# A change to a kernel

A Trainium2 kernel in raw Bass. Each change is traced through the code before it is run; then its result is given, and at the end why.

## The inputs

The reference program's inputs, by name, type and shape:

~~~text
x: float32 [32, 256, 128]
adj: float32 [32, 256, 256]
L0_gnn_w_se: float32 [3, 128]
L0_gnn_b_se: float32 [3]
L0_gnn_conv1_w: float32 [128, 128, 1]
L0_gnn_bn1_g: float32 [128]
L0_gnn_bn1_b: float32 [128]
L0_gnn_bn1_m: float32 [128]
L0_gnn_bn1_v: float32 [128]
L0_gnn_conv2_w: float32 [128, 128, 17]
L0_gnn_bn2_g: float32 [128]
L0_gnn_bn2_b: float32 [128]
L0_gnn_bn2_m: float32 [128]
L0_gnn_bn2_v: float32 [128]
L0_gnn_w_msg: float32 [128, 128]
L0_gnn_b_msg: float32 [128]
L0_gnn_w_ih: float32 [384, 256]
L0_gnn_b_ih: float32 [384]
L0_gnn_w_hh: float32 [384, 128]
L0_gnn_b_hh: float32 [384]
L0_ffn_gate_w: float32 [128, 16]
L0_ffn_gate_b: float32 [16]
L0_ffn_w1: float32 [16, 128, 256]
L0_ffn_w2: float32 [16, 128, 256]
L0_ffn_w3: float32 [16, 256, 128]
L1_gnn_W_t: float32 [128, 128]
L1_gnn_b_t: float32 [128]
L1_gnn_W_h: float32 [128, 128]
L1_gnn_theta: float32 [128, 128]
L1_ffn_gate_w: float32 [128, 8]
L1_ffn_gate_b: float32 [8]
L1_ffn_w1: float32 [8, 128, 512]
L1_ffn_b1: float32 [8, 512]
L1_ffn_w2: float32 [8, 512, 128]
L1_ffn_b2: float32 [8, 128]
L2_gnn_W_rel: float32 [128, 128]
L2_gnn_b_rel: float32 [128]
L2_gnn_W_root: float32 [128, 128]
L2_gnn_ln_gamma: float32 [128]
L2_gnn_ln_beta: float32 [128]
L2_ffn_W_fx: float32 [512, 128]
L2_ffn_b_fx: float32 [512]
L2_ffn_W_x: float32 [512, 128]
L2_ffn_b_x: float32 [512]
L2_ffn_W_slice: float32 [64, 64]
L2_ffn_b_slice: float32 [64]
L2_ffn_temperature: float32 [1, 8, 1, 1]
L2_ffn_hy_in_w: float32 [1168, 512]
L2_ffn_hy_conv_w: float32 [640, 3]
L2_ffn_hy_conv_b: float32 [640]
L2_ffn_hy_dt_bias: float32 [8]
L2_ffn_hy_A_log: float32 [8]
L2_ffn_hy_D: float32 [8]
L2_ffn_hy_fcD_w: float32 [8, 512]
L2_ffn_hy_norm_w: float32 [512]
L2_ffn_hy_out_w: float32 [512, 512]
L2_ffn_out_w: float32 [128, 512]
L2_ffn_out_b: float32 [128]
L3_gnn_Wq: float32 [128, 128]
L3_gnn_Wk: float32 [128, 128]
L3_gnn_Wv: float32 [128, 128]
L3_gnn_Wo: float32 [128, 128]
L3_gnn_bo: float32 [128]
L3_ffn_ln1_w: float32 [128]
L3_ffn_ln2_w: float32 [128]
L3_ffn_wq: float32 [128, 128]
L3_ffn_wk: float32 [64, 128]
L3_ffn_wv: float32 [64, 128]
L3_ffn_wo: float32 [128, 128]
L3_ffn_router_w: float32 [8, 128]
L3_ffn_w1: float32 [8, 341, 128]
L3_ffn_w2: float32 [8, 128, 341]
L3_ffn_w3: float32 [8, 341, 128]
~~~

## The kernel

This version passes the check below. Parts that the changes do not touch are left out, as marked.

~~~python
from contextlib import ExitStack
import numpy as np
import concourse.bass as bass
from concourse import mybir
F32 = mybir.dt.float32
F32R = mybir.dt.float32r
I32 = mybir.dt.int32
U32 = mybir.dt.uint32
ALU = mybir.AluOpType
ACT = mybir.ActivationFunctionType
AX = mybir.AxisListType
ds = bass.ds
P = 128
D = 128
GRAPHS, NODES = 32, 256
TILES = GRAPHS * NODES // P
TURN = 512
TT = TURN // P
TURNS = GRAPHS * NODES // TURN
# ... lines 20 to 29 left out
def then(eng, ins, sem, value):
    ins.then_inc(sem, 1)
    eng.wait_ge(sem, value)
# ... lines 33 to 36 left out
        for name, (rows, cols) in fields.items():
# ... lines 38 to 40 left out
        c, rows, cols = self.at[name]
# ... lines 42 to 44 left out
        for name, (c, rows, cols) in self.at.items():
            out[0:rows, c:c + cols] = np.reshape(arrays[name], (rows, cols))
        return out
LAYOUT = {}
# ... lines 49 to 81 left out
    for _ in range(4):
# ... lines 83 to 89 left out
        ins = v.tensor_scalar(h[:, k, :], c.src[:, t, :], c.rstd[:, ds(t, 1)], c.shift[:, ds(t, 1)],
                              ALU.mult, ALU.add)
    return ins
def finish_rows(v, c, turn, store=True):
# ... lines 94 to 105 left out
def hold(v, c, cell=1):
    v.tensor_copy(c.tick[:, cell:cell + 1], c.tick[:, 0:1])
# ... lines 108 to 110 left out
def wait_past(eng, sem, value):
    if not isinstance(value, int) or value > 0:
        eng.wait_ge(sem, value)
# ... lines 114 to 123 left out
        def sb(name, shape):
            return ctx.enter_context(nc.sbuf_tensor("g0_" + name, shape, F32))
        def sem(name):
            return c.sem("g0_" + name)
        h = sb("h", [P, TT, D])
        hT = [sb(f"hT{i}", [P, TURN]) for i in range(2)]
# ... lines 130 to 145 left out
        B = c.bank
# ... lines 147 to 153 left out
        dist_ps, exp_ready, A_ready = sem("dist_ps"), sem("exp_ready"), sem("A_ready")
# ... lines 155 to 159 left out
        outT_ready, out_ps, x_done = sem("outT_ready"), sem("out_ps"), sem("x_done")
# ... lines 161 to 296 left out
                def to_features(t):
                    pe.wait_ge(h_ready, t + 1)
                    for k in range(TT):
                        ins = pe.transpose(B[0][:, k * P:(k + 1) * P], h[:, k, :], c.ident[:])
                    ins.then_inc(hT_ps, 1)
# ... lines 302 to 392 left out
        def sb(n, shape, dt=F32):
            return ctx.enter_context(nc.sbuf_tensor(f"{name}_{n}", shape, dt))
# ... lines 395 to 407 left out
    E, B = m.count, c.bank
    with ExitStack() as ctx:
        def sb(n, shape, dt=F32):
            return ctx.enter_context(nc.sbuf_tensor(f"{name}_r_{n}", shape, dt))
        def sem(n):
            return c.sem(f"{name}_r_{n}")
        h = [sb(f"h{i}", [P, TT, D]) for i in range(2)]
        hT = [sb(f"hT{i}", [P, TURN]) for i in range(2)]
# ... lines 416 to 428 left out
                def front(t, par):
                    wait_past(v, hT_ps, t - 1)
                    wait_past(v, stored[par], 8 * (t - par))
                    normalise(v, c, t, h[par]).then_inc(h_ready, 1)
# ... lines 433 to 447 left out
                def turn(t, par, first, last):
                    a.wait_ge(hT_ps, t + 1)
                    wait_past(a, logits_ps, t - 1)
                    if "ln2" in w:
                        a.activation(hT[par][:], B[par][:], ACT.Copy, scale=w["ln2"]).then_inc(hT_ready, 1)
                    else:
                        a.activation(hT[par][:], B[par][:], ACT.Copy).then_inc(hT_ready, 1)
# ... lines 455 to 457 left out
                def to_features(t, par):
                    pe.wait_ge(h_ready, t + 1)
                    wait_past(pe, hT_ready, t - 1)
                    for k in range(TT):
                        ins = pe.transpose(B[par][:, k * P:(k + 1) * P], h[par][:, k, :], c.ident[:])
                    ins.then_inc(hT_ps, 1)
# ... lines 464 to 474 left out
def moe_slots(nc, c, name, m, w, r):
    E, B = m.count, c.bank
    N = TILES * E
    halves = [(i * 512, min(512, N - i * 512)) for i in range(-(-N // 512))]
    with ExitStack() as ctx:
        def sb(n, shape, dt=F32):
            return ctx.enter_context(nc.sbuf_tensor(f"{name}_s_{n}", shape, dt))
        def sem(n):
            return c.sem(f"{name}_s_{n}")
# ... lines 484 to 496 left out
        step, filled, upto_ready, shifted, exp_ready, chosen_ready, rank_ps = (
# ... lines 498 to 504 left out
        with nc.Block() as block:
# ... lines 506 to 526 left out
            def _(v):
# ... lines 528 to 563 left out
                now, far = 0, 1
                while far < TILES:
                    v.tensor_copy(scan[1 - now][:, 0:far, :], scan[now][:, 0:far, :])
                    done(v.tensor_tensor(scan[1 - now][:, far:, :], scan[now][:, far:, :], scan[now][:, 0:TILES - far, :], ALU.add))
                    now, far = 1 - now, far * 2
# ... lines 569 to 574 left out
                at, far = 0, 1
                while far < E:
                    v.tensor_copy(ends[1 - at][:, 0:far], ends[at][:, 0:far])
                    done(v.tensor_tensor(ends[1 - at][:, far:], ends[at][:, far:], ends[at][:, 0:E - far], ALU.add))
                    at, far = 1 - at, far * 2
# ... lines 580 to 606 left out
def moe_inverse(nc, c, name, m, w, r):
    B = c.bank
    STEPS = TT * m.top
    with ExitStack() as ctx:
        def sb(n, shape, dt=F32):
            return ctx.enter_context(nc.sbuf_tensor(f"{name}_i_{n}", shape, dt))
        def sem(n):
            return c.sem(f"{name}_i_{n}")
# ... lines 615 to 624 left out
                def turn(t, par, first, last):
                    wait_past(v, used_ps, t - 1)
                    for i in range(STEPS):
                        at, k = ds(t * TT + i % TT, 1), i // TT
                        v.tensor_scalar(lanes[par][:, i, :], w["lane_no"], r.lane[k][:, at], None, ALU.is_equal)
                        ins = v.tensor_scalar(tiles[par][:, i, :], w["tile_no"], r.tile[k][:, at], pair1[k][:, at],
                                              ALU.is_equal, ALU.mult)
                    ins.then_inc(hot_ready, 1)
# ... lines 633 to 643 left out
                def turn(t, par, first, last):
                    pe.wait_ge(hot_ready, t + 1)
                    for i in range(STEPS):
                        ins = pe.matmul(B[0][:, 0:m.tiles], lanes[par][:, i, :], tiles[par][:, i, :],
                                        start=(first and i == 0), stop=(last and i == STEPS - 1))
                    ins.then_inc(used_ps, 1)
                every_turn(pe, turn)
def moe_experts(nc, c, name, m, w, r):
    E, NCH, B = m.count, m.chunks, c.bank
    Q = 4
    QUADS = m.tiles // Q
    split = m.width > 512
    w1 = w["w1"].rearrange("p (e h) -> p e h", e=E)
    w3 = w["w3"].rearrange("p (e c d) -> p e c d", e=E, c=NCH)
    LAG_T, LAG_Y = 2, 3
    with ExitStack() as ctx:
        def sb(n, shape, dt=F32):
            return ctx.enter_context(nc.sbuf_tensor(f"{name}_e_{n}", shape, dt))
        def sem(n):
            return c.sem(f"{name}_e_{n}")
# ... lines 664 to 689 left out
        with nc.Block() as block:
            @block.gpsimd
            def _(g):
# ... lines 693 to 711 left out
                def quad(q, par, first, last):
# ... lines 713 to 721 left out
            def _(v):
# ... lines 723 to 746 left out
                def quad(q, par, first, last):
# ... lines 748 to 766 left out
            def _(a):
# ... lines 768 to 780 left out
                def quad(q, par, first, last):
# ... lines 782 to 796 left out
            def _(pe):
                def to_features(q, par):
                    pe.wait_ge(gathered[par], 8 * Q * (q - par) + 16 * Q)
                    wait_past(pe, xT_ready, q)
                    for k in range(Q):
                        ins = pe.transpose(B[0][:, k * P:(k + 1) * P], rows_in[par][:, k, :], c.ident[:])
                    ins.then_inc(xT_ps, 1)
# ... lines 804 to 835 left out
                def quad(q, par, first, last):
# ... lines 837 to 852 left out
def moe_combine(nc, c, name, m, w, r):
    with ExitStack() as ctx:
        def sb(n, shape, dt=F32):
            return ctx.enter_context(nc.sbuf_tensor(f"{name}_c_{n}", shape, dt))
        def sem(n):
            return c.sem(f"{name}_c_{n}")
# ... lines 859 to 864 left out
        with nc.Block() as block:
# ... lines 866 to 873 left out
            def _(v):
                def turn(t, par, first, last):
                    rows_ = ds(t * TT, TT)
# ... lines 877 to 898 left out
                def turn(t, par, first, last):
                    a.wait_ge(loaded[par], 8 * m.top * (t - par) + 16 * m.top)
                    for k in range(TT):
                        ins = a.activation(y[par][0][:, k, :], y[par][0][:, k, :], ACT.Copy, scale=r.gate[0][:, ds(t * TT + k, 1)])
                    ins.then_inc(weighted, 1)
                every_turn(a, turn)
LAYOUT["gnn1"] = Layout(theta=(P, D), w_t=(P, D), w_h=(P, D), b_t=(P, D))
def phase_gnn1(nc, c):
# ... lines 907 to 909 left out
    B = c.bank
    with ExitStack() as ctx:
        def sb(n, shape, dt=F32):
            return ctx.enter_context(nc.sbuf_tensor(f"g1_{n}", shape, dt))
        def sem(n):
            return c.sem(f"g1_{n}")
        h = sb("h", [P, TT, D])
        hT = [sb(f"hT{i}", [P, TURN]) for i in range(2)]
# ... lines 918 to 932 left out
        scaled, mixed, neg_ready, exp_ready = sem("scaled"), sem("mixed"), sem("neg_ready"), sem("exp_ready")
        elu_ready, x_sum = sem("elu_ready"), sem("x_sum")
        with nc.Block() as block:
# ... lines 936 to 947 left out
                def turn(t, par, first, last):
                    if not last:
                        degree_norm(t + 1, 1 - par)
                every_turn(g, turn)
            @block.vector
            def _(v):
                v.memset(one[:], 1.0).then_inc(one_ready, 1)
                def front(t, par):
# ... lines 956 to 1016 left out
            def _(pe):
                mm = pe.matmul
                def to_features(t):
                    pe.wait_ge(h_ready, t + 1)
                    wait_past(pe, hT_ready, t)
                    for k in range(TT):
                        ins = pe.transpose(B[0][:, k * P:(k + 1) * P], h[:, k, :], c.ident[:])
                    ins.then_inc(hT_ps, 1)
                def front(t, par):
# ... lines 1026 to 1056 left out
def phase_gnn2(nc, c):
# ... lines 1058 to 1060 left out
    B = c.bank
    def wide(ap):
        return ap[:, None, :].broadcast_to([P, TT, D])
    with ExitStack() as ctx:
        def sb(n, shape, dt=F32):
            return ctx.enter_context(nc.sbuf_tensor(f"g2_{n}", shape, dt))
        def sem(n):
            return c.sem(f"g2_{n}")
# ... lines 1069 to 1071 left out
        hT = [sb(f"hT{i}", [P, TURN]) for i in range(2)]
# ... lines 1073 to 1080 left out
        conv_ps, tail, x_sum = sem("conv_ps"), sem("tail"), sem("x_sum")
        with nc.Block() as block:
# ... lines 1083 to 1089 left out
            def _(g):
                def front(t, par):
                    g.wait_ge(ve2_ready, t + 1)
                    g.tensor_tensor(rstd2[:], ve2[:], c.minus_half[:, 0:TT], ALU.pow).then_inc(rstd2_ready, 1)
                    g.wait_ge(hn_ready, t + 1)
                    then(g, g.tensor_tensor(hg[:], hn[:], wide(w["gamma"]), ALU.mult), hg_ready, t + 1)
                    wait_past(g, conv_ps, t - 1)
                    g.tensor_tensor(h[par][:], hg[:], wide(w["beta"]), ALU.add).then_inc(h_ready, 1)
                front(0, 0)
                def turn(t, par, first, last):
                    if not last:
                        front(t + 1, 1 - par)
                every_turn(g, turn)
            @block.vector
            def _(v):
                def front(t, par):
# ... lines 1106 to 1134 left out
                def turn(t, par, first, last):
                    a.wait_ge(hT_ps, t + 1)
                    a.activation(hT[par][:], B[0][:], ACT.Copy).then_inc(hT_ready, 1)
                    a.wait_ge(agg_ps, t + 1)
                    a.activation(aggT[:], B[1][:], ACT.Copy).then_inc(agg_ready, 1)
# ... lines 1140 to 1166 left out
KC = IN2 // P
# ... lines 1168 to 1174 left out
def phase_ffn2(nc, c):
# ... lines 1176 to 1185 left out
    B = c.bank
    LG = (B[3], B[2])
    def heads(ap):
# ... lines 1189 to 1191 left out
    with ExitStack() as ctx:
        def sb(n, shape, dt=F32):
            return ctx.enter_context(nc.sbuf_tensor(f"f2_{n}", shape, dt))
        def sem(n):
            return c.sem(f"f2_{n}")
        h, hT, xmT = sb("h", [P, TT, D]), sb("hT", [P, TURN]), sb("xmT", [P, KC, TURN])
# ... lines 1198 to 1233 left out
        with nc.Block() as block:
# ... lines 1235 to 1250 left out
            def _(v):
# ... lines 1252 to 1268 left out
                def soft_a(t, k):
                    n = (t * TT + k) * 2
                    v.wait_ge(lg_ps, t * TT + k + 1)
                    bank, lg = LG[k % 2][:], heads(LG[k % 2][:])
# ... lines 1273 to 1282 left out
                def pooled(t, g):
# ... lines 1284 to 1286 left out
                    for a in range(2):
                        rows_ = slice(a * HD2, (a + 1) * HD2)
# ... lines 1289 to 1292 left out
                    for a in range(2):
                        rows_ = slice(a * HD2, (a + 1) * HD2)
# ... lines 1295 to 1301 left out
                def convolve(t, pad, weights, bias, out, k_range, done, n):
                    for tap in range(TAPS2 - 1, -1, -1):
                        for k in k_range:
                            src = pad[:, k, :, tap:tap + SL]
# ... lines 1306 to 1405 left out
            def _(a):
# ... lines 1407 to 1427 left out
                def tail_o(t):
                    a.wait_ge(ot_ps, t + 1)
                    for hh in range(2):
                        rows_ = slice(hh * HD2, (hh + 1) * HD2)
# ... lines 1432 to 1438 left out
                def turn(t, par, first, last):
# ... lines 1440 to 1445 left out
                    a.activation(xpad[:, :, :, TAPS2 - 1:], B[5][:].rearrange("p (k a s) -> p k a s", k=KC, a=2), ACT.Copy).then_inc(xpad_ready, 1)
                    a.wait_ge(bcd_ps, t + 1)
                    a.activation(bcpad[:, :, :, TAPS2 - 1:], B[6][0:NS2, 0:2 * P].rearrange("p (k a s) -> p k a s", k=2, a=2), ACT.Copy)
                    a.activation(dtr[:], B[6][:, 2 * P:2 * P + 2 * HEADS2], ACT.Copy).then_inc(bcd_ready, 1)
# ... lines 1450 to 1466 left out
                    a.activation(xtok[:], B[5][:], ACT.Copy).then_inc(xtok_ready, 1)
# ... lines 1468 to 1486 left out
                    a.activation(tx[:], yg[:], ACT.Square, accum_out=ms[:]).then_inc(ms_ready, 1)
# ... lines 1488 to 1495 left out
            def _(pe):
                mm = pe.matmul
                def to_features(t):
                    pe.wait_ge(h_ready, t + 1)
                    wait_past(pe, swT_ready, t * TT - TT)
                    for k in range(TT):
                        ins = pe.transpose(B[0][:, k * P:(k + 1) * P], h[:, k, :], c.ident[:])
                    ins.then_inc(hT_ps, 1)
                def fx_piece(t, k):
                    pe.wait_ge(hT_ready, t + 1)
                    wait_past(pe, fx_ready, t * TT + k)
                    mm(B[1][:], hT[:, k * P:(k + 1) * P], w["w_fx"], start=True, stop=True).then_inc(fx_ps, 1)
                def xm_piece(t, j):
                    wait_past(pe, xm_ready, t * KC + j)
                    mm(B[2][:], w["w_x"][:, j * P:(j + 1) * P], hT[:], start=True, stop=True).then_inc(xm_ps, 1)
# ... lines 1511 to 1547 left out
                def tail_fin(t):
# ... lines 1549 to 1553 left out
                    ins.then_inc(fin_ps, 1)
# ... lines 1555 to 1561 left out
                def turn(t, par, first, last):
                    more = not last
                    pe.wait_ge(fx_ready, t * TT + TT)
                    wait_past(pe, x_sum, t - 1)
# ... lines 1566 to 1653 left out
                        lg_piece(t + 1, 3)
                    swT_piece(t, par, 3, None)
                every_turn(pe, turn)
                tail_y(TURNS - 1, None)
                tail_o(TURNS - 1, None)
# ... lines 1659 to 1667 stand in the diff
    w = {n: L.view(W, n) for n in L.at}
    B = c.bank
# ... lines 1670 to 1693 stand in the diff
        def sem(n):
# ... lines 1695 to 1726 stand in the diff
                do(t, u - lag)
            elif not first:
                do(t - 1, u - lag + U)
        with nc.Block() as block:
            @block.sync
            def _(sp):
                if not causal:
                    def load(t, par, first, last):
                        if not first:
                            wait_past(sp, low_ready, (t - 1) * U)
# ... lines 1737 to 1739 left out
            def _(g):
                def front(t, par):
                    if causal:
                        g.wait_ge(ve2_ready, t + 1)
                        g.tensor_tensor(rs2[:], ve2[:], c.minus_half[:, 0:TT], ALU.pow).then_inc(rs2_ready, 1)
                    else:
                        g.wait_ge(log_ready, t + 1)
                        g.tensor_tensor(nla[par][:], nla[par][:], minus1[:, 0:1, None].broadcast_to([P, 4, NODES]),
                                        ALU.mult).then_inc(nla_ready, 1)
                if not causal:
                    g.memset(minus1[:], -1.0).then_inc(minus1_ready, 1)
                    g.wait_ge(minus1_ready, 1)
                front(0, 0)
                def turn(t, par, first, last):
                    if not last:
                        front(t + 1, 1 - par)
                every_turn(g, turn)
            @block.vector
            def _(v):
                if not causal:
                    v.memset(tiny[:], 1e-6)
                    v.memset(vv[0][:, :, :, HD_G:], 0.0)
                    v.memset(vv[1][:, :, :, HD_G:], 0.0).then_inc(fill, 1)
                def front_n(t, par):
# ... lines 1764 to 1778 left out
                    then(v, ins, rms, t * 3 + 3)
                    mean_square(v, ve2, mv2, rms2, t, ve2_ready)
                def front_h(t, par):
                    v.wait_ge(rs2_ready, t + 1)
                    wait_past(v, hT_ps, t)
# ... lines 1784 to 1808 stand in the diff
                        other = w["far"][:, c0:c0 + keys] if causal else nla[par][:, 2 * g + qt, :]
# ... lines 1810 to 1828 stand in the diff
                    rows_ = ds(t * TT, TT)
                    if causal:
                        then(v, v.tensor_tensor(c.xs[:], tiles4(FIN[:]), c.X1[:, rows_, :], ALU.add), x_sum, t + 1)
                        v.tensor_tensor(c.X[:, rows_, :], c.X[:, rows_, :], c.xs[:], ALU.add)
                        v.tensor_scalar(c.X1[:, rows_, :], c.xs[:], 1.0, None, ALU.mult)
# ... lines 1834 to 1836 left out
                        then(v, v.tensor_tensor(c.xs[:], c.xs[:], w["bo"][:, None, :].broadcast_to([P, TT, D]), ALU.add), x_done, t + 1)
                        finish_rows(v, c, t)
                front_n(0, 0)
                if causal:
                    front_h(0, 0)
# ... lines 1842 to 1858 stand in the diff
                            tail(t - 1, 1 - par, u)
                        if not last:
                            if u == AT["front_n"]:
                                front_n(t + 1, 1 - par)
# ... lines 1863 to 1874 left out
            def _(a):
                def log_adj(t, par):
                    a.wait_ge(adj_ready[par], 8 * (t - par) + 16)
                    a.activation(nla[par][:], nla[par][:], ACT.Ln, bias=tiny[:]).then_inc(log_ready, 1)
                def evac_hT(t, par):
                    a.wait_ge(hT_ps, t + 1)
                    if causal:
# ... lines 1882 to 1890 stand in the diff
                def evac_v(t, par):
                    a.wait_ge(v_ps, t + 1)
                    width = VW if causal else HD_G
# ... lines 1894 to 1911 stand in the diff
                if not causal:
                    a.wait_ge(fill, 1)
# ... lines 1914 to 1948 stand in the diff
                        wait_past(pe, x_sum, t - 2)
                    else:
                        wait_past(pe, onT_ready, t - 1)
                    for k in range(TT):
                        ins = pe.transpose(HT[:, k * P:(k + 1) * P], h[:, k, :], c.ident[:])
                    ins.then_inc(hT_ps, 1)
                def q_proj(t):
                    pe.wait_ge(hT_ready, t + 1)
                    wait_past(pe, v_ready, t)
                    if not causal:
                        wait_past(pe, x_sum, t - 1)
# ... lines 1960 to 1962 left out
                    ins.then_inc(q_ps, 1)
                def k_proj(t):
                    if causal:
                        pe.wait_ge(q_ready, t + 1)
                        mm(B[1][:], w["wk"], hT[:], start=True, stop=True)
                        ins = mm(B[0][:], w["wk_rot"], hT[:], start=True, stop=True)
                    else:
# ... lines 1970 to 1993 stand in the diff
                    wait_past(pe, pt_ready, n)
                    for qt, kt, col in BLOCKS:
# ... lines 1996 to 2034 stand in the diff
                    if u == AT["onT"]:
                        pe.wait_ge(on_ready, t + 1)
                        for k in range(TT):
                            ins = pe.transpose(ONT[:, k * P:(k + 1) * P], on[:, k, :], c.ident[:])
                        ins.then_inc(onT_ps, 1)
                    if u == AT["final"]:
                        pe.wait_ge(onT_ready, t + 1)
# ... lines 2042 to 2076 stand in the diff
          "ffn2": phase_ffn2,
          "gnn3": lambda nc, c: phase_attention(nc, c, "gnn3"), "att3": lambda nc, c: phase_attention(nc, c, "att3")}
PHASES.update({n: (lambda nc, c, n=n: phase_moe(nc, c, n)) for n in MOE})
def program(nc, dram, order):
    with ExitStack() as ctx:
# ... lines 2082 to 2084 left out
        def sb(name, shape, dt=F32):
            return ctx.enter_context(nc.sbuf_tensor(name, shape, dt))
        c.sem = lambda name: ctx.enter_context(nc.semaphore(name))
# ... lines 2088 to 2102 left out
        c.bank = [ctx.enter_context(nc.psum_tensor(f"bank{i}", [P, 512], F32)) for i in range(8)]
        c.dma_sem = {(name, n, i): c.sem(f"{name}_{n}{i}") for name in MOE for n in ("gathered", "scattered") for i in range(2)}
        c.w_ready = {n: c.sem("w_ready_" + n) for n in order}
# ... lines 2106 to 2114 left out
        with nc.Block() as block:
            @block.sync
            def _(sp):
                sp.dma_start(c.block[order[0]], dram[order[0]]).then_inc(c.w_ready[order[0]], 16)
# ... lines 2119 to 2142 left out
                def sem(n):
                    used.append(phase.enter_context(nc.semaphore(n)))
                    return used[-1]
# ... lines 2146 to 2159 left out
def rows(a):
# ... lines 2161 to 2163 left out
    return dict(order=rows(m.count - np.arange(m.count)), tile_no=rows(np.arange(m.tiles)), lane_no=rows(np.arange(P)),
                token1=lane + P * np.arange(TILES) + 1, spare1=2 * TOKENS + lane + P * np.arange(m.tiles) + 1)
def layout_arrays(inp):
# ... lines 2167 to 2178 left out
        first = np.concatenate([a["w1"], a["w2"]], 2) if m.gated else a["w1"]
# ... lines 2180 to 2196 left out
    out["ffn2"] = dict(
        w_fx=a["W_fx"].T, b_fx=rows(a["b_fx"]), w_x=a["W_x"].T, b_x=a["b_x"].reshape(KC, P).T, w_slice=diagonal,
        b_slice=rows(np.tile(a["b_slice"], HEADS2)), temp=rows(a["temperature"]), in_w=chunks(a["hy_in_w"].T),
        conv_x=chunks(conv[:IN2]), convb_x=cb[:IN2].reshape(KC, P).T,
        conv_bc=conv[IN2:].reshape(2, NS2, TAPS2).transpose(1, 0, 2), convb_bc=cb[IN2:].reshape(2, NS2).T,
        dt_bias=rows(np.tile(a["hy_dt_bias"], 2)), a_log=rows(np.tile(a["hy_A_log"], 2)), skip=rows(a["hy_D"]),
        fcd=chunks(a["hy_fcD_w"].T), norm_w=rows(a["hy_norm_w"]), hy_out=chunks(a["hy_out_w"].T),
        out_w=chunks(a["out_w"].T), out_b=rows(a["out_b"]),
# ... lines 2205 to 2211 stand in the diff
    d = np.arange(P) % HD_A
    turned = np.arange(P) // HD_A * HD_A + (d + HD_A // 2) % HD_A
    kv = np.arange(P) // HD_A // 2 * HD_A + d
    angle = np.outer(1.0 / 10000.0 ** (np.arange(0, HD_A, 2, dtype=np.float32) / HD_A),
                     np.arange(NODES, dtype=np.float32))[d % (HD_A // 2)]
    q, k_ = np.arange(P)[:, None], np.arange(NODES)[None, :]
    far = np.concatenate([k_[:, :P] > q, k_ > q + P], 1) * np.float32(1e30)
# ... lines 2219 to 2225 stand in the diff
    first = np.concatenate([a["w1"], a["w3"]], 1)
    out["ffn3"] = dict(ln2=a["ln2_w"], gate_w=a["router_w"].T, w1=first.transpose(2, 0, 1),
                       w3=second.reshape(m.count, m.chunks, P, D).transpose(2, 0, 1, 3), **moe_numbers(m))
    return {n: LAYOUT[n].pack(out[n]) for n in out}
ORDER = ["gnn0", "ffn0", "gnn1", "ffn1", "gnn2", "ffn2", "gnn3", "att3", "ffn3"]
# ... lines 2231 to 2244 left out
~~~

## The check

Each version is built for the chip and then run in the instruction-level simulator with its race detector on. The run must end, and the outputs must be finite and agree with the reference within bounds. A version can fail by a data race, a semaphore race, a deadlock, NaN or inf, wrong values, a read of memory that it has not written, or a refusal by the build. The simulator fills memory that was never written with NaN and refuses most reads of bytes that still belong to an earlier tile.

## Change 1, to the kernel above

~~~diff
--- before.py
+++ after.py
@@ -1659,9 +1659,9 @@
                 tail_p(TURNS - 1, None)
                 tail_fin(TURNS - 1)
 HD_G, HD_A = 16, 32
-LAYOUT["gnn3"] = Layout(wq=(P, D), wk=(P, D), wv=(P, D), qmask=(P, 8), wo=(P, D), bo=(P, D))
+LAYOUT["gnn3"] = Layout(wq=(P, D), wk=(P, D), wv=(P, D), qmask=(P, 2), wo=(P, D), bo=(P, D))
 LAYOUT["att3"] = Layout(ln1=(P, 1), wq=(P, D), wq_rot=(P, D), wk=(P, D), wk_rot=(P, D), wv=(P, D), cos=(P, NODES),
-                        sin=(P, NODES), qmask=(P, 4), far=(P, 384), wo=(P, D))
+                        sin=(P, NODES), far=(P, 384), wo=(P, D))
 def phase_attention(nc, c, name):
     L = LAYOUT[name]
     W = c.block[name]
@@ -1670,24 +1670,31 @@
     causal = name == "att3"
     NH = 4 if causal else 8
     U = 2 * NH
+    QUADS = U // 4
     SPAN = [(0, 128), (128, 256)] if causal else [(0, 256), (256, 256)]
     BLOCKS = [(0, 0, 0), (1, 0, 128), (1, 1, 256)] if causal else [(0, 0, 0), (1, 0, 128), (0, 1, 256), (1, 1, 384)]
     WIDTH = 384 if causal else 512
-    SCORE_BANKS = [B[2], B[3], B[5]]
-    bank_of = [u % 3 for u in range(U)]
-    if U == 16:
-        bank_of[15] = 1
+    SCORE_BANKS = [B[2], B[3], B[5]] if causal else [B[2], B[3], B[5], B[6]]
+    PV_BANK = B[6] if causal else B[7]
+    bank_of = [u % len(SCORE_BANKS) for u in range(U)]
     back = []
     for u in range(U):
         k = 1
         while bank_of[(u - k) % U] != bank_of[u]:
             k += 1
         back.append(k)
-    LAG_T, LAG_PV = 2, 3
+    LAG_T = 2
+    PARITIES = 1 if causal else 2
+    def place(u):
+        quad, j = u // 4, u % 4
+        g, parity = quad // PARITIES, quad % PARITIES
+        return g, j, parity, PARITIES * j + parity
+    def evac_on_act(u):
+        return causal or u % 2 == 1
     if causal:
-        AT = dict(evac=2, oT=3, norm_o=3, onT=4, final=5, rows=5, front_n=0, front_h=1, t=2, hT=2, q=3, rope_q=4, k=5, rope_k=6, v=7)
+        AT = dict(oT=4, norm_o=4, onT=5, final=6, rows=7, front_n=0, front_h=1, t=2, hT=2, q=3, rope_q=4, k=5, rope_k=6, v=7)
     else:
-        AT = dict(evac=2, oT=4, norm_o=5, onT=6, final=8, rows=9, front_n=7, t=8, hT=8, q=9, k=10, v=15)
+        AT = dict(oT=5, norm_o=5, onT=6, final=8, rows=9, front_n=7, t=8, hT=8, q=9, k=10, v=13)
     with ExitStack() as ctx:
         def sb(n, shape, dt=F32):
             return ctx.enter_context(nc.sbuf_tensor(f"{name}_{n}", shape, dt))
@@ -1695,32 +1702,31 @@
             return c.sem(f"{name}_{n}")
         h = sb("h", [P, TT, D])
         hT = sb("hT", [P, TURN])
-        qm = [sb(f"qm{i}", [P, NH, TURN]) for i in range(2)]
+        qm = [sb(f"qm{i}", [P, PARITIES, TURN]) for i in range(2)]
         kT = [sb(f"kT{i}", [P, TURN]) for i in range(2)]
         VW = 32
         vv = [sb(f"v{i}", [P, TT, NH, VW]) for i in range(2)]
         low = [sb(f"low{u}", [P, 2]) for u in range(4)]
         prob = [sb(f"prob{u}", [P, 512]) for u in range(4)]
-        probT = [sb(f"probT{u}", [P, 512]) for u in range(2)]
+        probT = [sb(f"probT{u}", [P, 512]) for u in range(8)]
         sums, rsum = [sb(f"sums{i}", [P, TT, NH]) for i in range(2)], sb("rsum", [P, TT, NH])
-        OB = 1 if causal else 2
-        oe = [sb(f"oe{i}", [P, TURN]) for i in range(OB)]
+        oe = [sb(f"oe{i}", [P, TURN]) for i in range(PARITIES)]
         on, onT = sb("on", [P, TT, D]), sb("onT", [P, TURN])
         if causal:
-            t1, qk = sb("t1", [P, TURN]), sb("qk", [P, TURN])
+            t1 = sb("t1", [P, TURN])
             bn2, mv2, ve2, rs2 = sb("bn2", [P, TT, 6]), sb("mv2", [P, TT, 2]), sb("ve2", [P, TT]), sb("rs2", [P, TT])
         else:
             nla = [sb(f"nla{i}", [P, 4, NODES]) for i in range(2)]
             tiny, minus1 = sb("tiny", [P, 1]), sb("minus1", [P, 1])
         (fill, h_ready, hT_ps, hT_ready, q_ps, q_ready, k_ps, k_ready, v_ps, v_ready, sc_ps, low_ready, exp_ready, pt_ps,
-         pt_ready, pv_ps, oe0_ready, oT_ps, rsum_ready, on_ready, onT_ps, onT_ready, fin_ps, x_sum, x_done) = (sem(n) for n in (
+         pt_ready, pv_ps, oe_ready, oT_ps, rsum_ready, on_ready, onT_ps, onT_ready, fin_ps, x_sum, x_done) = (sem(n) for n in (
              "fill h_ready hT_ps hT_ready q_ps q_ready k_ps k_ready v_ps v_ready sc_ps low_ready exp_ready pt_ps "
-             "pt_ready pv_ps oe0_ready oT_ps rsum_ready on_ready onT_ps onT_ready fin_ps x_sum x_done").split())
+             "pt_ready pv_ps oe_ready oT_ps rsum_ready on_ready onT_ps onT_ready fin_ps x_sum x_done").split())
         if causal:
             (rms, rms2, ve2_ready, rs2_ready, rope) = (sem(n) for n in "rms rms2 ve2_ready rs2_ready rope".split())
         else:
             adj_ready = [sem(f"adj_ready{i}") for i in range(2)]
-            (minus1_ready, log_ready, nla_ready, oe1_ready) = (sem(n) for n in "minus1_ready log_ready nla_ready oe1_ready".split())
+            (minus1_ready, log_ready, nla_ready) = (sem(n) for n in "minus1_ready log_ready nla_ready".split())
         HT, OT, ONT, FIN = (B[7], (B[7],), B[7], B[7]) if causal else (B[0], (B[0], B[1]), B[0], B[1])
         def lagged(t, u, lag, first, do):
             if u >= lag:
@@ -1784,25 +1790,24 @@
                     for k in range(TT):
                         ins = v.tensor_scalar(h[:, k, :], c.X1[:, ds(t * TT + k, 1), :], rs2[:, k:k + 1], None, ALU.mult)
                     ins.then_inc(h_ready, 1)
-                def rope_into(t, n, ps, done, out):
+                def rope_into(t, n, ps, scale, out):
                     v.wait_ge(ps, t + 1)
                     def two(ap):
                         return ap.rearrange("p (g n) -> p g n", g=2)
                     wide = [w[x][:, None, :].broadcast_to([P, 2, NODES]) for x in ("cos", "sin")]
-                    v.tensor_tensor(two(t1[:]), two(B[1][:]), wide[0], ALU.mult)
-                    then(v, v.tensor_tensor(two(B[0][:]), two(B[0][:]), wide[1], ALU.mult), rope, n + 1)
-                    return v.tensor_tensor(out[:], B[0][:], t1[:], ALU.add)
+                    v.scalar_tensor_tensor(two(t1[:]), two(B[1][:]), scale, wide[0], ALU.mult, ALU.mult)
+                    then(v, v.scalar_tensor_tensor(two(B[0][:]), two(B[0][:]), scale, wide[1], ALU.mult, ALU.mult), rope, n + 1)
+                    return v.tensor_tensor(out, B[0][:], t1[:], ALU.add)
                 def rope_q(t, par):
-                    then(v, rope_into(t, t * 3, q_ps, None, qk), rope, t * 3 + 2)
-                    for i in range(NH):
-                        ins = v.tensor_scalar(qm[par][:, i, :], qk[:], w["qmask"][:, i:i + 1], None, ALU.mult)
-                    ins.then_inc(q_ready, 1)
+                    rope_into(t, t * 2, q_ps, -HD_A ** -0.5, qm[par][:, 0, :]).then_inc(q_ready, 1)
                 def rope_k(t, par):
-                    rope_into(t, t * 3 + 2, k_ps, None, kT[par]).then_inc(k_ready, 1)
+                    rope_into(t, t * 2 + 1, k_ps, 1.0, kT[par][:]).then_inc(k_ready, 1)
                 def scores_low(t, par, u):
-                    n, g = t * U + u, u // NH
+                    n, g = t * U + u, place(u)[0]
+                    v.wait_ge(c.w_ready[name], 16)
+                    if not causal and u == 0:
+                        v.wait_ge(nla_ready, t + 1)
                     v.wait_ge(sc_ps, n + 1)
-                    hold(v, c, 2 + u % 4)
                     bank = SCORE_BANKS[bank_of[u]]
                     for qt, (c0, keys) in enumerate(SPAN):
                         blk = bank[:, c0:c0 + keys]
@@ -1810,19 +1815,21 @@
                         ins = v.tensor_tensor_reduce(blk, blk, other, 1.0, FLT_MAX, ALU.add, ALU.min, low[u % 4][:, qt:qt + 1])
                     ins.then_inc(low_ready, 1)
                 def evac_T(t, u):
+                    if evac_on_act(u):
+                        return
                     n = t * U + u
                     v.wait_ge(pt_ps, n + 1)
-                    wait_past(v, pv_ps, n - 1)
-                    v.tensor_copy(probT[u % 2][:, 0:WIDTH], B[4][:, 0:WIDTH]).then_inc(pt_ready, 1)
+                    wait_past(v, pv_ps, t * QUADS + u // 4 - 1)
+                    v.tensor_copy(probT[u % 8][:, 0:WIDTH], B[4][:, 0:WIDTH]).then_inc(pt_ready, 1)
                 def norm_o(t, par):
                     v.wait_ge(oT_ps, t + 1)
                     then(v, v.reciprocal(rsum[:], sums[par][:]), rsum_ready, t + 1)
-                    hd, heads = (HD_A, 4) if causal else (HD_G, 4)
-                    for j in range(OB):
-                        some = slice(j * heads, (j + 1) * heads)
+                    hd = HD_A if causal else HD_G
+                    for j in range(PARITIES):
+                        some = slice(j, NH, PARITIES)
                         ins = v.tensor_tensor(on[:].rearrange("p k (i d) -> p k i d", d=hd)[:, :, some, :],
                                               OT[j][:].rearrange("p (k i d) -> p k i d", k=TT, d=32)[:, :, :, 0:hd],
-                                              rsum[:, :, some, None].broadcast_to([P, TT, heads, hd]), ALU.mult)
+                                              rsum[:, :, some, None].broadcast_to([P, TT, 4, hd]), ALU.mult)
                     ins.then_inc(on_ready, 1)
                 def new_rows(t, par):
                     v.wait_ge(fin_ps, t + 1)
@@ -1842,17 +1849,12 @@
                     rope_q(0, 0)
                     rope_k(0, 0)
                 def tail(t, par, u):
-                    if u == AT["evac"] and not causal:
-                        v.wait_ge(pv_ps, (t + 1) * U)
-                        v.tensor_copy(oe[1][:], B[7][:]).then_inc(oe1_ready, 1)
                     if u == AT["norm_o"]:
                         norm_o(t, par)
                     if u == AT["rows"]:
                         new_rows(t, par)
                 def turn(t, par, first, last):
                     for u in range(U):
-                        if not causal and u == 0:
-                            v.wait_ge(nla_ready, t + 1)
                         scores_low(t, par, u)
                         lagged(t, u, LAG_T, first, evac_T)
                         if not first:
@@ -1882,9 +1884,11 @@
                         a.activation(hT[:], HT[:], ACT.Copy, scale=w["ln1"]).then_inc(hT_ready, 1)
                     else:
                         a.activation(hT[:], HT[:], ACT.Copy).then_inc(hT_ready, 1)
-                def evac_q(t, par, i):
+                def evac_q(t, par):
                     a.wait_ge(q_ps, t + 1)
-                    a.activation(qm[par][:, i, :], B[1][:], ACT.Copy, scale=w["qmask"][:, i:i + 1]).then_inc(q_ready, 1)
+                    for i in range(2):
+                        ins = a.activation(qm[par][:, i, :], B[1][:], ACT.Copy, scale=w["qmask"][:, i:i + 1])
+                    ins.then_inc(q_ready, 1)
                 def evac_k(t, par):
                     a.wait_ge(k_ps, t + 1)
                     a.activation(kT[par][:], B[0][:], ACT.Copy).then_inc(k_ready, 1)
@@ -1894,18 +1898,31 @@
                     a.activation(vv[par][:, :, :, 0:width], B[1][:].rearrange("p (k i d) -> p k i d", k=TT, i=NH), ACT.Copy).then_inc(v_ready, 1)
                 def exp(t, par, u):
                     n = t * U + u
+                    g, _, _, i = place(u)
                     a.wait_ge(low_ready, n + 1)
                     wait_past(a, pt_ps, n - 3)
                     bank = SCORE_BANKS[bank_of[u]]
                     for qt, (c0, keys) in enumerate(SPAN):
                         ins = a.activation(prob[u % 4][:, c0:c0 + keys], bank[:, c0:c0 + keys], ACT.Exp,
                                            bias=low[u % 4][:, qt:qt + 1], scale=-1.0,
-                                           accum_out=sums[par][:, 2 * (u // NH) + qt, u % NH:u % NH + 1])
+                                           accum_out=sums[par][:, 2 * g + qt, i:i + 1])
                     ins.then_inc(exp_ready, 1)
+                def evac_T(t, u):
+                    if not evac_on_act(u):
+                        return
+                    n = t * U + u
+                    a.wait_ge(pt_ps, n + 1)
+                    wait_past(a, pv_ps, t * QUADS + u // 4 - 1)
+                    a.activation(probT[u % 8][:, 0:WIDTH], B[4][:, 0:WIDTH], ACT.Copy).then_inc(pt_ready, 1)
+                def evac_o(t, quad):
+                    n = t * QUADS + quad
+                    g, _, parity, _ = place(4 * quad)
+                    half = quad % 2 * NODES
+                    a.wait_ge(pv_ps, n + 1)
+                    if quad == 0:
+                        wait_past(a, oT_ps, t)
+                    a.activation(oe[parity][:, g * NODES:(g + 1) * NODES], PV_BANK[:, half:half + NODES], ACT.Copy).then_inc(oe_ready, 1)
                 def tail(t, u):
-                    if u == AT["evac"]:
-                        a.wait_ge(pv_ps, (t + 1) * U)
-                        a.activation(oe[0][:], B[6][:], ACT.Copy).then_inc(oe0_ready, 1)
                     if u == AT["onT"]:
                         a.wait_ge(onT_ps, t + 1)
                         a.activation(onT[:], ONT[:], ACT.Copy).then_inc(onT_ready, 1)
@@ -1914,35 +1931,40 @@
                     log_adj(0, 0)
                 evac_hT(0, 0)
                 if not causal:
-                    for i in range(NH):
-                        evac_q(0, 0, i)
+                    evac_q(0, 0)
                     evac_k(0, 0)
                 evac_v(0, 0)
                 def turn(t, par, first, last):
                     for u in range(U):
                         exp(t, par, u)
+                        lagged(t, u, LAG_T, first, evac_T)
+                        if u == 3 and not first:
+                            evac_o(t - 1, QUADS - 1)
+                        elif u % 4 == 3 and u > 3:
+                            evac_o(t, u // 4 - 1)
                         if not first:
                             tail(t - 1, u)
                         if not last:
                             if not causal:
                                 if u == AT["front_n"]:
                                     log_adj(t + 1, 1 - par)
-                                if AT["k"] <= u < AT["k"] + NH // 2:
-                                    evac_q(t + 1, 1 - par, 2 * (u - AT["k"]))
-                                    evac_q(t + 1, 1 - par, 2 * (u - AT["k"]) + 1)
-                                if u == AT["k"] + NH // 2 - 1:
+                                if u == AT["q"]:
+                                    evac_q(t + 1, 1 - par)
+                                if u == AT["k"]:
                                     evac_k(t + 1, 1 - par)
                             if u == AT["hT"]:
                                 evac_hT(t + 1, 1 - par)
                             if u == AT["v"]:
                                 evac_v(t + 1, 1 - par)
                 every_turn(a, turn)
+                for u in range(U - LAG_T, U):
+                    evac_T(TURNS - 1, u)
+                evac_o(TURNS - 1, QUADS - 1)
                 for u in range(U):
                     tail(TURNS - 1, u)
             @block.tensor
             def _(pe):
                 mm = pe.matmul
-                QN = 1 if causal else NH
                 def to_features(t):
                     pe.wait_ge(h_ready, t + 1)
                     if causal:
@@ -1970,24 +1992,26 @@
                         ins = mm(B[0][:], w["wk"], hT[:], start=True, stop=True)
                     ins.then_inc(k_ps, 1)
                 def v_proj(t):
-                    if causal:
-                        pe.wait_ge(k_ready, t + 1)
-                    else:
-                        pe.wait_ge(q_ready, t * NH + NH)
+                    pe.wait_ge(k_ready if causal else q_ready, t + 1)
                     for k in range(TT):
                         ins = mm(B[1][:, k * P:(k + 1) * P], hT[:, k * P:(k + 1) * P], w["wv"], start=True, stop=True)
                     ins.then_inc(v_ps, 1)
-                def scores(t, par, u):
-                    n, g, i = t * U + u, u // NH, u % NH
-                    if u == 0:
-                        pe.wait_ge(q_ready, (t + 1) * QN)
+                def scores(t, par, units):
+                    if units[0] == 0:
+                        pe.wait_ge(q_ready, t + 1)
                         pe.wait_ge(k_ready, t + 1)
-                    wait_past(pe, exp_ready, n - back[u] + 1)
+                    last_of = max(t * U + u - back[u] + 1 for u in units) if isinstance(t, int) else \
+                        t * U + max(u - back[u] + 1 for u in units)
+                    wait_past(pe, exp_ready, last_of)
                     for qt, (c0, keys) in enumerate(SPAN):
-                        q0 = g * NODES + qt * P
-                        ins = mm(SCORE_BANKS[bank_of[u]][:, c0:c0 + keys], qm[par][:, i, q0:q0 + P],
-                                 kT[par][:, g * NODES:g * NODES + keys], start=True, stop=True)
-                    ins.then_inc(sc_ps, 1)
+                        for u in units:
+                            g, j, parity, _ = place(u)
+                            rows_ = slice(32 * j, 32 * j + 32)
+                            q0 = g * NODES + qt * P
+                            ins = mm(SCORE_BANKS[bank_of[u]][:, c0:c0 + keys], qm[par][rows_, parity, q0:q0 + P],
+                                     kT[par][rows_, g * NODES:g * NODES + keys], start=True, stop=True)
+                            if qt == 1:
+                                ins.then_inc(sc_ps, 1)
                 def turn_T(t, u):
                     n = t * U + u
                     pe.wait_ge(exp_ready, n + 1)
@@ -1996,39 +2020,37 @@
                         src = SPAN[qt][0] + kt * P
                         ins = pe.transpose(B[4][:, col:col + P], prob[u % 4][:, src:src + P], c.ident[:])
                     ins.then_inc(pt_ps, 1)
-                def product_v(par_of):
-                    def do(t, u):
-                        n, g, i = t * U + u, u // NH, u % NH
-                        par = par_of(t, u)
-                        pe.wait_ge(pt_ready, n + 1)
-                        if u == 0:
-                            pe.wait_ge(v_ready, t + 1)
-                            wait_past(pe, oe0_ready, t)
-                            if not causal:
-                                wait_past(pe, oe1_ready, t)
-                        q = 32 * (i % 4)
-                        pT = probT[u % 2]
-                        bank = B[6 + i // 4]
-                        for kt in range(2):
+                def product_v(t, par, quad):
+                    n = t * QUADS + quad
+                    pe.wait_ge(pt_ready, t * U + 4 * quad + 4)
+                    if quad == 0:
+                        pe.wait_ge(v_ready, t + 1)
+                    wait_past(pe, oe_ready, n - 1)
+                    half = quad % 2 * NODES
+                    for kt in range(2):
+                        for j in range(4):
+                            u = 4 * quad + j
+                            g, _, _, i = place(u)
+                            pT = probT[u % 8]
+                            out = PV_BANK[32 * j:32 * j + 32, half:half + NODES]
                             if causal and kt == 1:
-                                dst, src = bank[q:q + 32, g * NODES + P:(g + 1) * NODES], pT[:, 256:384]
+                                dst, src = PV_BANK[32 * j:32 * j + 32, half + P:half + NODES], pT[:, 256:384]
                             else:
-                                dst, src = bank[q:q + 32, g * NODES:(g + 1) * NODES], pT[:, kt * 256:kt * 256 + 256]
+                                dst, src = out, pT[:, kt * 256:kt * 256 + 256]
                             ins = mm(dst, vv[par][:, 2 * g + kt, i, :], src, start=(kt == 0), stop=(kt == 1), skip_group_check=True)
-                        ins.then_inc(pv_ps, 1)
-                    return do
+                    ins.then_inc(pv_ps, 1)
                 def tail(t, u):
                     if u == AT["oT"]:
-                        pe.wait_ge(oe0_ready, t + 1)
+                        pe.wait_ge(oe_ready, (t + 1) * QUADS)
                         if causal:
-                            if not (isinstance(t, int) and t >= TURNS - 2):
+                            if isinstance(t, int) and t >= TURNS - 2:
+                                wait_past(pe, x_sum, t)
+                            else:
                                 pe.wait_ge(hT_ready, t + 3)
-                        else:
-                            pe.wait_ge(oe1_ready, t + 1)
-                            if not (isinstance(t, int) and t == TURNS - 1):
-                                pe.wait_ge(v_ready, t + 2)
-                                pe.wait_ge(k_ready, t + 2)
-                        for j in range(OB):
+                        elif not (isinstance(t, int) and t == TURNS - 1):
+                            pe.wait_ge(v_ready, t + 2)
+                            pe.wait_ge(k_ready, t + 2)
+                        for j in range(PARITIES):
                             for k in range(TT):
                                 ins = pe.transpose(OT[j][:, k * P:(k + 1) * P], oe[j][:, k * P:(k + 1) * P], c.ident[:])
                         ins.then_inc(oT_ps, 1)
@@ -2042,35 +2064,52 @@
                         for k in range(TT):
                             ins = mm(FIN[:, k * P:(k + 1) * P], onT[:, k * P:(k + 1) * P], w["wo"], start=True, stop=True)
                         ins.then_inc(fin_ps, 1)
+                def front(t, u):
+                    if u == AT["t"]:
+                        to_features(t)
+                    if u == AT["q"]:
+                        q_proj(t)
+                    if u == AT["k"]:
+                        k_proj(t)
+                    if u == AT["v"]:
+                        v_proj(t)
                 if not causal:
                     pe.wait_ge(fill, 1)
                 to_features(0)
                 q_proj(0)
                 k_proj(0)
                 v_proj(0)
-                def turn(t, par, first, last):
-                    pv = product_v(lambda tt, uu: par if tt is t else 1 - par)
+                if not causal:
+                    scores(0, 0, (0, 1))
+                def turn(t, par, first, last):
                     for u in range(U):
-                        scores(t, par, u)
-                        lagged(t, u, LAG_T, first, turn_T)
-                        lagged(t, u, LAG_PV, first, pv)
+                        if causal:
+                            scores(t, par, (u,))
+                            lagged(t, u, LAG_T, first, turn_T)
+                            if u == 2 and not first:
+                                product_v(t - 1, 1 - par, QUADS - 1)
+                            if u == 6:
+                                product_v(t, par, 0)
+                        elif u % 2 == 0:
+                            lagged(t, u, LAG_T, first, turn_T)
+                            if u + 2 < U:
+                                scores(t, par, (u + 2, u + 3))
+                            elif not last:
+                                scores(t + 1, 1 - par, (0, 1))
+                        else:
+                            if u == 3 and not first:
+                                product_v(t - 1, 1 - par, QUADS - 1)
+                            elif u % 4 == 3 and u > 3:
+                                product_v(t, par, u // 4 - 1)
+                            lagged(t, u, LAG_T, first, turn_T)
                         if not first:
                             tail(t - 1, u)
                         if not last:
-                            if u == AT["t"]:
-                                to_features(t + 1)
-                            if u == AT["q"]:
-                                q_proj(t + 1)
-                            if u == AT["k"]:
-                                k_proj(t + 1)
-                            if u == AT["v"]:
-                                v_proj(t + 1)
+                            front(t + 1, u)
                 every_turn(pe, turn)
-                last_pv = product_v(lambda tt, uu: 1)
-                for u in range(U, U + LAG_PV):
-                    if u - LAG_T < U:
-                        turn_T(TURNS - 1, u - LAG_T)
-                    last_pv(TURNS - 1, u - LAG_PV)
+                for u in range(U - LAG_T, U):
+                    turn_T(TURNS - 1, u)
+                product_v(TURNS - 1, 1, QUADS - 1)
                 for u in range(U):
                     tail(TURNS - 1, u)
 PHASES = {"gnn0": phase_gnn0, "gnn1": phase_gnn1, "gnn2": phase_gnn2,
@@ -2205,7 +2244,7 @@
         masks=np.stack([same & (i[:, None] < i[None, :]), same & (i[:, None] > i[None, :])], 1).astype(np.float32))
     a = of("L3_gnn_")
     i = np.arange(P)
-    head = (i[:, None] // HD_G == np.arange(8)[None, :])
+    head = (i[:, None] // HD_G % 2 == np.arange(2)[None, :])
     out["gnn3"] = dict(wq=a["Wq"].T, wk=a["Wk"].T, wv=a["Wv"].T, qmask=head * np.float32(-HD_G ** -0.5), wo=a["Wo"].T,
                        bo=rows(a["bo"]))
     a = of("L3_ffn_")
@@ -2219,7 +2258,7 @@
     out["att3"] = dict(
         ln1=a["ln1_w"], wq=a["wq"].T, wq_rot=a["wq"].T[:, turned], wk=a["wk"].T[:, kv], wk_rot=a["wk"].T[:, kv[turned]],
         wv=a["wv"].T[:, kv], cos=np.cos(angle), sin=np.sin(angle) * np.where(d < HD_A // 2, -1, 1)[:, None],
-        qmask=(np.arange(P)[:, None] // HD_A == np.arange(4)[None, :]) * np.float32(-HD_A ** -0.5), far=far, wo=a["wo"].T)
+        far=far, wo=a["wo"].T)
     m = MOE["ffn3"]
     second = np.zeros((m.count, 3 * P, D), np.float32)
     second[:, 0:m.hidden] = a["w2"].transpose(0, 2, 1)
~~~

### Trace

**1. Hunks in order.**
- Layouts: gnn3 `qmask` goes (P,8) to (P,2); att3 loses `qmask`.
- Constants: `QUADS`, four score banks for gnn3 (B2, B3, B5, B6), `PV_BANK` B7 (gnn3) or B6 (att3), `place`, `evac_on_act`, new `AT`.
- Buffers: `qm` has 2 or 1 planes, `probT` 2 to 8 tiles, `oe` has PARITIES tiles, `qk` gone; `oe0_ready`/`oe1_ready` become `oe_ready`.
- Vector: rope by `scalar_tensor_tensor`; `scores_low` loses `hold` and gains two waits; `evac_T` partly leaves; `norm_o` takes strided heads.
- Scalar: `evac_q` is one call, `evac_T` and `evac_o` are added, with a drain.
- Tensor: scores in 32-row tiles, `product_v` per quad, tail waits, turn order, drain.
- Host: `qmask` data.

**2. Head mapping.** gnn3: quad 0 is g=0 parity 0 (heads 0,2,4,6), quad 1 parity 1, quads 2 and 3 are g=1. Head 2j+parity lies in rows 32j..32j+31, and `i // 16 % 2 == parity` keeps its 16 rows. Slicing `rows_` excludes the other heads. `oe[parity]` row block j is head 2j+parity, and `slice(j, NH, PARITIES)` with j=parity selects the same heads in `on` and `rsum`. att3: PARITIES=1, head j, rows 32j, and the old mask is replaced by the slice. The scale `-HD_A ** -0.5` moves into both rope products, so their sum carries it once. Values agree.

**3. Rope.** `rope` now rises once per call: `rope_q` waits for 2t+1, `rope_k` for 2t+2. In turn 0 these are 1 and 2; in turn 7, 15 and 16. Each product has one PSUM input plus an SBUF table. The add reads B0 and SBUF `t1`, again one PSUM input, as the PSUM page of the Trainium skill requires. Overwriting `t1` in `rope_k` follows `q_ready`, then `k_proj`, then `k_ps`. Closed.

**4. Score banks.** gnn3: `bank_of[u]=u%4`, `back` is 4. At PE u=6, `scores(8,9)` waits `exp_ready >= 16t+6`, so exps 0..5 are done; bank users 4 and 5 have finished. At u=14, turn t+1 units (0,1) wait for 16(t+1)-2, so exp 13 is done; their predecessors are 12 and 13. The initial call gives -2 and is skipped, banks being unused. att3: `back` = 2,2,5,3,3,3,3,3. Unit 2 reuses `low[2]` from four units back; its own wait covers five back, but PE already waited at unit 1 for the exp three units before unit 2. Closed.

Can two row tiles write one bank together? A pair uses different banks. In gnn3 bank u%4 always belongs to row tile j=u%4; in att3 the exp wait separates reuse. The first unit's second matmul increments `sc_ps` before the second unit's, and the TensorE page says matmuls complete in program order, so n+1 names unit n.

**5. Two engines incrementing `pt_ready`.** In gnn3 even units increment from vector, odd from scalar. Could a vector increment overtake a scalar one? `turn_T(n)` has `wait_past(pe, pt_ready, n)`, and evacuation n waits `pt_ps >= n+1`. With n=4, PE waits for evacuations 0..3 before producing `pt_ps` 5, so only one evacuation is outstanding. A value has one possible increment. Closed, and B4 is likewise never written while read.

**6. `probT`.** Unit u uses slot u%8; the previous reader is two quads earlier. `pv_ps >= t*QUADS + u//4 - 1` for u=9, t=3 is 13: products 0..12 done, and the old reader is quad index 12. For t=0, u=0..7 the value is at most 0. Closed.

**7. PV bank halves.** `product_v(n)` waits `oe_ready >= n-1`, leaving evacuation n-1 possibly unfinished in the other half of the same bank. Can PE write while scalar reads, a collision by the PSUM page? The product also waits `pt_ready >= t*U+4*quad+4`. The last of those increments is unit 4quad+3, which is odd and hence on scalar in gnn3; in att3 all are on scalar. Scalar issues that `evac_T` at slot 4quad+5. It issues `evac_o` of the preceding quad at slot 4quad+3. For gnn3 quad 1: `evac_o(0)` at slot 7, `evac_T(7)` at slot 9, then the product at PE slot 11. For quad 0 of the next turn, `evac_o` of quad 3 is at slot 3 and `evac_T(3)` at slot 5. For att3: `evac_o(t,0)` slot 7 precedes `evac_T(t,7)` at next slot 1; `evac_o(t,1)` slot 3 precedes `evac_T(3)` at slot 5. The skill gives ScalarE a strict FIFO queue, so the earlier read precedes that increment. Collision closed.

Zero regions: the four j groups are in separate quadrants. Each `start` clears bits in the other half too, but that half is complete and only its data is read. att3 kt=1 adds only to the upper 128 columns, which kt=0 wrote.

**8. Deadlock trace, gnn3 middle turn.** PE u=1 does `turn_T(t-1,15)`; scalar u=1 evacuates it after `exp(t,1)`, whose scores were issued at the previous u=14. PE u=3 does the old quad 3 product and then `turn_T(1)`; scalar u=3 does `evac_T(1)`, then `evac_o(3)`. PE u=5 waits `oe_ready >= 4t`: available. Vector `norm_o` at 5, PE `onT` at 6, scalar `onT` at 6, PE final at 8, vector rows at 9, `q_proj` at 9 waits for that `x_sum`. PE u=7 product needs `evac_T(3)` from scalar slot 5. Q, K and V evacuations at 9, 10 and 13 match PE, ahead of u=14. No cycle.

att3: product at u=2 needs scalar slot 1; `evac_o` slot 3; oT at 4; onT at 5; final at 6; rows at 7. Product at u=6 needs `evac_T(3)` from slot 5. K at 5 needs `rope_q` at 4; V at 7 needs `rope_k` at 6. No cycle. The drain has two transposes, two evacuations, one product and one `evac_o`, then tails. Vector's own drain lines are left out.

**9. B7 in att3.** oT waits `hT_ready >= t+3` normally: `to_features(t+2)` ran at u=2, itself waiting `x_sum >= t`. For t=14, 15 there is no such front, and the new `x_sum >= t` covers the previous FIN read. Closed.

**10. Other reuse.** `oe` is overwritten at quad 0 only after `oT_ps >= t`. `sums[par]` is rewritten two turns later, after `onT` has passed through `norm_o`. `vv[1-par]` is rewritten after `v_proj`, issued behind the last product reading it. Space falls: `probT` adds 12 KiB, `qm` gives back 24 KiB or 12 KiB, and att3 also drops 2 KiB of `qk`.

**11. Removed `hold`.** It wrote a `tick` cell that no printed `scores_low` line reads. `low` goes to scalar under `low_ready` on the last reduce. `far` is now guarded by `w_ready`, `nla` by `nla_ready` at u=0. Nothing printed depends on `hold`.

**12. Weighing.** No fault follows. The riskiest access is the PE write of one PV half beside scalar's read of the other; `pe.wait_ge(pt_ready, t * U + 4 * quad + 4)` closes it through scalar's order. Residual doubt lies in builder acceptance of 32-row tiles and strided head slices, and in the removed `hold`. The forecast is a pass.

Verdict before the run: it passes the check (chance of passing: 75 in 100).

### Result

The version passed the check.

## Why change 1 passed

A near version failed with a data race:

~~~text
PsumBankConflict: PSUM bank conflict (core 0): PE WRITE(bank7) and the earlier DVE READ(bank7) both use PSUM bank 7, partitions 0-31, and nothing orders them: the earlier instruction is DVE instruction #6983 and engine PE is only synchronized with DVE instructions through #6982.
Prior Instruction I-18230 : DVE TensorTensor wait:S[att3_fin_ps]>=15 out=[dt.float32@xs_set:[[512, 128], [1, 512]]] in=[dt.float32@bank7_set:[[512, 128], [1, 512]], dt.float32@X1_set+7168:[[8192, 128], [1, 512]]] op=AluOpType.add  update:S[att3_x_sum]++1
[cut]
~~~

From that version to this one:

~~~diff
--- before.py
+++ after.py
@@ -1805,6 +1805,8 @@
                 def scores_low(t, par, u):
                     n, g = t * U + u, place(u)[0]
+                    v.wait_ge(c.w_ready[name], 16)
+                    if not causal and u == 0:
+                        v.wait_ge(nla_ready, t + 1)
                     v.wait_ge(sc_ps, n + 1)
-                    v.wait_ge(c.w_ready[name], 16)
                     bank = SCORE_BANKS[bank_of[u]]
                     for qt, (c0, keys) in enumerate(SPAN):
@@ -1854,6 +1856,4 @@
                 def turn(t, par, first, last):
                     for u in range(U):
-                        if not causal and u == 0:
-                            v.wait_ge(nla_ready, t + 1)
                         scores_low(t, par, u)
                         lagged(t, u, LAG_T, first, evac_T)
@@ -2044,5 +2044,7 @@
                         pe.wait_ge(oe_ready, (t + 1) * QUADS)
                         if causal:
-                            if not (isinstance(t, int) and t >= TURNS - 2):
+                            if isinstance(t, int) and t >= TURNS - 2:
+                                wait_past(pe, x_sum, t)
+                            else:
                                 pe.wait_ge(hT_ready, t + 3)
                         elif not (isinstance(t, int) and t == TURNS - 1):
~~~

In att3, `HT, OT, ONT, FIN` all name `B[7]`, so the oT transposes of tail t overwrite the bank that vector reads in `new_rows(t - 1)`. Normally `to_features(t + 2)`, which PE runs before them, orders them: it waits `x_sum >= t`. For t = 14 and 15 no such front exists, and `wait_past(pe, x_sum, t)` supplies the order.

The near version lacks that wait. Its message names the vector add waiting `att3_fin_ps` >= 15, the read of tail 14, against a PE write of bank7; the next one that the code issues after that read's `fin_ps` is the oT transposes of tail 15. Vector does that read at `rows=7` of turn 15, just after its last `scores_low`. PE is synchronized through #6982, one instruction before #6983, which fits: `exp_ready`, `pt_ready` and `oe_ready` lead back to that last `scores_low` and not to the add.

The kernel before the change also skipped the wait for those tails. There `rows=5` came before the vector's last `scores_low` and vector did every `evac_T`, so later `low_ready` and `pt_ready` increments carried the order. The change moved rows to 7 and att3's evacuations to scalar. The PSUM page forbids two engines on one bank and quadrant at once; the message shows no order. Whether the two would meet on a chip was not run.

The trace in hindsight. Step 9 decided it: "the new `x_sum >= t` covers the previous FIN read". Recounted, tail 15 waits for 15, the increment of the add that the near version left unordered. The last step instead named the PV halves as riskiest, and step 7 does close them. The pass settles the builder's acceptance of 32-row tiles and strided head slices, and the removed `hold` as far as the simulator checks. Step 8 left the vector's drain open, since its lines are left out; the run ended without a hang.

To carry over. When a change moves a consumer later in a turn, or moves work to another engine, recheck the last turns, where the front that carried a bank's reuse wait is absent, for an order that only the moved instructions gave.
